# A change to a kernel

A Trainium2 kernel in Tile for eight cores. Each change is traced through the code before it is run; then its result is given, and at the end why.

## The inputs

From the reference program:

~~~python
kernel_name = 'mk_seq_postln_d2_jaxref_r4_eaa70e'
~~~

The reference program's inputs, by name, type and shape, before any split over the cores:

~~~text
L0_attn_x: bfloat16 [4, 1024, 256]
L0_attn_Wq: bfloat16 [256, 256]
L0_attn_bq: bfloat16 [256]
L0_attn_Wk: bfloat16 [256, 256]
L0_attn_bk: bfloat16 [256]
L0_attn_Wv: bfloat16 [256, 256]
L0_attn_bv: bfloat16 [256]
L0_attn_Wo: bfloat16 [256, 256]
L0_attn_bo: bfloat16 [256]
L0_ffn_w_gate: bfloat16 [8, 256]
L0_ffn_W1: bfloat16 [8, 256, 1024]
L0_ffn_b1: bfloat16 [8, 1024]
L0_ffn_W2: bfloat16 [8, 1024, 256]
L0_ffn_b2: bfloat16 [8, 256]
L1_attn_h_filter: bfloat16 [4, 256]
L1_attn_g_filter: bfloat16 [4, 256]
L1_attn_h_synth: bfloat16 [4, 256]
L1_attn_g_synth: bfloat16 [4, 256]
L1_attn_norm_gamma: bfloat16 [256]
L1_attn_norm_beta: bfloat16 [256]
L1_ffn_gate_w: bfloat16 [8, 256]
L1_ffn_w1: bfloat16 [8, 256, 256]
L1_ffn_b1: bfloat16 [8, 256]
L1_ffn_w2: bfloat16 [8, 256, 256]
L1_ffn_b2: bfloat16 [8, 256]
~~~

## The kernel

This version passes the check below.

~~~python
import numpy as np
from collections import deque
import ml_dtypes
from concourse import mybir
import concourse.bass as bass
A = mybir.ActivationFunctionType
OP = mybir.AluOpType
AX = mybir.AxisListType
f32 = mybir.dt.float32
bf = mybir.dt.bfloat16
u32 = mybir.dt.uint32
RG = [list(range(8))]
E_ = mybir.EngineType
def input_shard_spec():
    return {"L0_attn_x": (("core_a", "core_b"), None, None)}
def _consts():
    c = np.zeros((128, 4, 128), np.float32)
    c[:, 0, :] = np.eye(128)
    p = np.arange(128)
    c[:, 1, :] = (p[:, None] == (p[None, :] // 32) * 32 + 16)
    c[:, 2, :] = (p[:, None] // 16 == p[None, :] // 16)
    c[:, 3, 0:4] = (p[:, None] // 32 == p[None, 0:4]) & (p[:, None] % 32 < 16)
    c[:, 3, 32:33] = p[:, None] % 32 == 16
    return c.astype(ml_dtypes.bfloat16)
def kernel(tc, ins, outs):
    nc = tc.nc
    STAGE = 9
    cst_d = nc.inline_tensor(_consts(), name="cst")
    NC = 4
    m = np.zeros((2, 128, 2), np.float32)
    m[1, :, 0] = 1.0
    m[0, :, 1] = 1.0
    msk_d = nc.inline_tensor(m, name="msk")
    io_d = nc.inline_tensor(np.tile(np.arange(8, dtype=np.float32)[None, None, :], (128, 4, 1)), name="io8")
    pid = nc.partition_id()
    hb = pid % 2
    pair = pid // 2
    with tc.sbuf_pool(name="sb", bufs=1) as sb, tc.sbuf_pool(name="wk", bufs=3) as wk, tc.sbuf_pool(name="hp", bufs=4) as hpp, tc.sbuf_pool(name="w1p", bufs=3) as w1p, \
            tc.psum_pool(name="ps", bufs=2) as ps, tc.psum_pool(name="pso", bufs=2) as pso, tc.psum_pool(name="pss", bufs=2) as pss:
        def bank(dt=f32):
            return ps.tile([128, 512 if dt == f32 else 1024], dt, name="bank", tag="bank")
        def bank2(dt=f32):
            return pso.tile([128, 512 if dt == f32 else 1024], dt, name="bank2", tag="bank2")
        xs = sb.tile([128, 8, 256], bf, name="xs")
        xv = ins["L0_attn_x"]
        cst = sb.tile([128, NC, 128], bf, name="cst_sb")
        wn = {n: sb.tile([128, 2, 256], bf, name="w" + n) for n in "qkvo"}
        def load_w(n, eng):
            eng.dma_start(out=wn[n][:], in_=ins["L0_attn_W" + n][:, :].rearrange("(c p) i -> p c i", p=128))
        def load_x(k, off):
            nc.sync.dma_start(
                out=xs[:, 4 * k:4 * k + 4, :].rearrange("p (a b) d -> p a b d", a=2),
                in_=xv[0, bass.ds(off, 512), :].rearrange("(a p b) d -> p a b d", a=2, p=128, b=2))
        nc.scalar.dma_start(out=cst[:], in_=cst_d[:, :, :])
        ident, sel, bmask, hsum = (cst[:, i, :] for i in range(4))
        load_x(0, hb * 512)
        load_w("q", nc.scalar)
        rows = sb.tile([1, 5, 256], bf, name="rows")
        nc.sync.dma_start(out=rows[:, 3, :], in_=ins["L0_attn_bq"][None, :])
        load_w("k", nc.scalar)
        load_x(1, (1 - hb) * 512)
        load_w("v", nc.sync)
        nc.sync.dma_start(out=rows[:, 4, :], in_=ins["L0_attn_bv"][None, :])
        load_w("o", nc.sync)
        msk = sb.tile([128, 2], f32, name="msk_sb")
        nc.sync.dma_start(out=msk[:], in_=msk_d[bass.ds(hb, 1), :, :].rearrange("a p b -> p (a b)"))
        io8 = sb.tile([128, 4, 8], f32, name="io8_sb")
        nc.sync.dma_start(out=io8[:], in_=io_d[:, :, :])
        nc.sync.dma_start(out=rows[:, 0, :], in_=ins["L0_attn_bo"][None, :])
        nc.sync.dma_start(out=rows[:, 1, :], in_=ins["L1_attn_norm_gamma"][None, :])
        nc.sync.dma_start(out=rows[:, 2, :], in_=ins["L1_attn_norm_beta"][None, :])
        filt = sb.tile([16, 256], bf, name="filt")
        for i, n in enumerate(("h_filter", "g_filter", "h_synth", "g_synth")):
            nc.sync.dma_start(out=filt[4 * i:4 * i + 4, :], in_=ins["L1_attn_" + n][:, :])
        gates = sb.tile([8, 2, 256], bf, name="gates")
        nc.sync.dma_start(out=gates[:, 0, :], in_=ins["L0_ffn_w_gate"][:, :])
        nc.sync.dma_start(out=gates[:, 1, :], in_=ins["L1_ffn_gate_w"][:, :])
        fb1 = sb.tile([64, 128], bf, name="fb1")
        nc.sync.dma_start(out=fb1[:], in_=ins["L0_ffn_b1"][:, :].rearrange("e (c p) -> (e c) p", p=128))
        gb1 = sb.tile([8, 256], bf, name="gb1")
        nc.sync.dma_start(out=gb1[:], in_=ins["L1_ffn_b1"][:, :])
        fb2 = sb.tile([8, 256], bf, name="fb2")
        nc.sync.dma_start(out=fb2[:], in_=ins["L0_ffn_b2"][:, :])
        gb2 = sb.tile([8, 256], bf, name="gb2")
        nc.sync.dma_start(out=gb2[:], in_=ins["L1_ffn_b2"][:, :])
        W2 = sb.tile([128, 8, 8, 256], bf, name="W2")
        def load_w1(e):
            w = w1p.tile([128, 2, 1024], bf, name="w1")
            nc.sync.dma_start(out=w[:], in_=ins["L0_ffn_W1"][e].rearrange("(c p) f -> p c f", p=128))
            return w
        un = sb.tile([128, 2, 8, 2, 256], bf, name="un", tag="big")
        u1n, u2n = un[:, 0], un[:, 1]
        for e in range(0, 8, 2):
            nc.sync.dma_start(out=u1n[:, e:e + 2], in_=ins["L1_ffn_w1"][e:e + 2].rearrange("e (c p) f -> p e c f", p=128))
            nc.sync.dma_start(out=u2n[:, e:e + 2], in_=ins["L1_ffn_w2"][e:e + 2].rearrange("e (c p) f -> p e c f", p=128))
        for e in range(8):
            nc.sync.dma_start(out=W2[:, e], in_=ins["L0_ffn_W2"][e].rearrange("(c p) f -> p c f", p=128))
        WT = {}
        for n in "qk":
            WT[n] = sb.tile([128, 2, 16, 32], bf, name="WT" + n)
            nc.vector.memset(WT[n][:], 0.0)
        prow = sb.tile([1, 16, 32], bf, name="prow")
        nc.vector.memset(prow[:], 0.0)
        ones = sb.tile([128, 512], bf, name="ones")
        nc.vector.memset(ones[:], 1.0)
        mhalf = sb.tile([128, 4], f32, name="mhalf")
        nc.vector.memset(mhalf[:], -0.5)
        euler = sb.tile([128, 16], f32, name="euler")
        nc.vector.memset(euler[:], float(np.e))
        warm = sb.tile([128, 1], f32, name="warm")
        nc.scalar.activation(warm[:], mhalf[:, 0:1], A.Exp)
        vaug = sb.tile([128, 8, 16, 32], bf, name="vaug")
        nc.gpsimd.memset(vaug[:], 0.0)
        nc.gpsimd.memset(vaug[:, :, :, 16:17], 1.0)
        kcol = sb.tile([128, 1], f32, name="kcol")
        bqc = sb.tile([128, 4], f32, name="bqc")
        def wT_psum(w, bk):
            b = bk(bf)
            for c in range(2):
                for o in range(2):
                    nc.tensor.transpose(b[:, 256 * c + 128 * o:256 * c + 128 * o + 128], w[:, o, 128 * c:128 * c + 128], ident)
            return b
        xT = sb.tile([128, 2, 1024], bf, name="xT")
        def x_trans(k, act):
            for c in range(2):
                b = bank(bf)
                for t in range(4):
                    nc.tensor.transpose(b[:, 128 * t:128 * t + 128], xs[:, 4 * k + t, 128 * c:128 * c + 128], ident)
                (nc.scalar.copy if act and c == 0 else nc.vector.tensor_copy)(xT[:, c, 512 * k:512 * k + 512], b[:, 0:512])
        QT = sb.tile([128, 4, 512], bf, name="QT")
        KT = sb.tile([128, 4, 1024], bf, name="KT")
        def proj_q(g, extra=None):
            b = bank()
            for c in range(2):
                nc.tensor.matmul(b[:], lhsT=WT["q"][:, c, 4 * g:4 * g + 4, :].rearrange("p h d -> p (h d)"), rhs=xT[:, c, 0:512], start=c == 0, stop=c == 1 and extra is None)
            if extra is not None:
                nc.tensor.matmul(b[:], lhsT=extra[0], rhs=extra[1], start=False, stop=True)
            nc.vector.tensor_scalar(out=QT[:, g, :], in0=b[:], scalar1=bqc[:, g:g + 1], scalar2=None, op0=OP.add)
        def proj_k(g, hf, act=False):
            b = bank()
            for c in range(2):
                nc.tensor.matmul(b[:], lhsT=WT["k"][:, c, 4 * g:4 * g + 4, :].rearrange("p h d -> p (h d)"), rhs=xT[:, c, 512 * hf:512 * hf + 512], start=c == 0, stop=c == 1)
            if act:
                nc.scalar.activation(KT[:, g, 512 * hf:512 * hf + 512], b[:], A.Identity, bias=kcol[:])
            else:
                nc.vector.tensor_scalar(out=KT[:, g, 512 * hf:512 * hf + 512], in0=b[:], scalar1=kcol[:], scalar2=None, op0=OP.add)
        WvT = sb.tile([128, 2, 256], bf, name="WvT")
        def v_block(k2):
            b = bank()
            for i in range(2):
                for c in range(2):
                    nc.tensor.matmul(b[:, 256 * i:256 * i + 256], lhsT=xT[:, c, 128 * (2 * k2 + i):128 * (2 * k2 + i) + 128], rhs=WvT[:, c, :], start=c == 0, stop=c == 1)
            nc.vector.tensor_copy(vaug[:, 2 * k2:2 * k2 + 2, :, 0:16], b[:].rearrange("p (k h d) -> p k h d", k=2, h=16))
        on = [sb.tile([128, 2, 256], bf, name=f"on{hf}") for hf in range(2)]
        last_exp = [None]
        fill = deque()
        S_t, E_t, O_t = {}, {}, {}
        steps = [(hf, g, pr, k2) for hf in range(2) for g in range(4) for pr in range(2) for k2 in range(4)]
        def S(i):
            hf, g, pr, k2 = steps[i]
            s = S_t[i] = pss.tile([128, 2, 2, 256], f32, name="s")
            for kk in range(2):
                kt = 2 * k2 + kk
                for a in range(2):
                    j = 2 * pr + a
                    nc.tensor.matmul(s[:, a, kk, :], lhsT=KT[32 * j:32 * j + 17, g, 128 * kt:128 * kt + 128], rhs=QT[32 * j:32 * j + 17, g, 256 * hf:256 * hf + 256], start=True, stop=True, tile_position=(32 * j, 0))
        def E(i):
            e = E_t[i] = wk.tile([128, 2, 2, 256], bf, name="e")
            last_exp[0] = nc.scalar.activation(e[:], S_t.pop(i)[:], A.Exp, scale=0.25).ins
        def AV(i):
            hf, g, pr, k2 = steps[i]
            if i % 8 == 0:
                O_t[hf, g] = pso.tile([128, 256], f32, name="o_ps", tag="bank2")
            o_ps, e = O_t[hf, g], E_t.pop(i)
            for kk in range(2):
                kt = 2 * k2 + kk
                for a in range(2):
                    j = 2 * pr + a
                    nc.tensor.matmul(o_ps[32 * j:32 * j + 32, :], lhsT=vaug[:, kt, 4 * g + j, :], rhs=e[:, a, kk, :], start=kt == 0, stop=kt == 7, tile_position=(0, 32 * j))
            if i % 8 == 7:
                o_sb = wk.tile([128, 256], bf, name="o_sb")
                nc.vector.tensor_copy(o_sb[:], o_ps[:])
                fill.appendleft(light(normalise, hf, g, o_sb))
        def normalise(hf, g, o_sb):
            b = bank(bf)
            for t in range(2):
                nc.tensor.transpose(b[:, 128 * t:128 * t + 128], o_sb[:, 128 * t:128 * t + 128], ident)
            bv = b[:, 0:256].rearrange("p (t h d) -> p t h d", t=2, h=4)
            rc = wk.tile([128, 2, 4, 1], f32, name="rc")
            nc.vector.reciprocal(rc[:], bv[:, :, :, 16:17])
            nc.vector.tensor_tensor(out=on[hf][:, :, 64 * g:64 * g + 64].rearrange("p t (h d) -> p t h d", h=4), in0=bv[:, :, :, 0:16], in1=rc[:].to_broadcast([128, 2, 4, 16]), op=OP.mult)
        def keep_warm(n=1):
            b = bank()
            for _ in range(n):
                nc.tensor.matmul(b[:], lhsT=ones[:, 0:128], rhs=ones[:], start=True, stop=True)
        def light(fn, *a):
            def f():
                fn(*a)
            f.light = True
            return f
        def feed():
            if not fill:
                return keep_warm()
            f = fill.popleft()
            f()
            if getattr(f, "light", False):
                feed()
        def run(lo, hi):
            S(lo)
            S(lo + 1)
            for i in range(lo, hi):
                E(i)
                if i + 2 < hi:
                    S(i + 2)
                AV(i)
                feed()
        WoT = sb.tile([128, 2, 256], bf, name="WoT")
        brow = sb.tile([1, 256], bf, name="brow")
        bvc = sb.tile([128, 2], bf, name="bvc")
        def side_wo():
            b = wT_psum(wn["o"], bank)
            nc.vector.tensor_copy(WoT[:].rearrange("p c o -> p (c o)"), b[:, 0:512])
            b = bank()
            for c in range(2):
                nc.tensor.matmul(b[:, c:c + 1], lhsT=rows[:, 4, 128 * c:128 * c + 128], rhs=ones[0:1, 0:1], start=True, stop=True)
            nc.vector.tensor_copy(bvc[:], b[:, 0:2])
        def side_bo():
            b = bank()
            for c in range(2):
                nc.tensor.matmul(b[0:1, 0:256], lhsT=bvc[:, c:c + 1], rhs=WoT[:, c, :], start=c == 0, stop=c == 1)
            nc.vector.tensor_tensor(out=brow[:], in0=b[0:1, 0:256], in1=rows[:, 0, :], op=OP.add)
        gbt = sb.tile([128, 512], bf, name="gbt")
        def side_gb():
            b = bank()
            nc.tensor.matmul(b[:], lhsT=ones[0:1, 0:128], rhs=rows[:, 1:3, :].rearrange("p a b -> p (a b)"), start=True, stop=True)
            nc.vector.tensor_copy(gbt[:], b[:])
        gT = sb.tile([128, 2, 2, 8], bf, name="gT")
        fT = sb.tile([128, 2, 16], f32, name="fT")
        b1T = sb.tile([128, 64], f32, name="b1T")
        g1T = sb.tile([128, 2, 8], f32, name="g1T")
        fx = sb.tile([128, 2, 18], f32, name="fx")
        D = sb.tile([128, 2, 18, 128], bf, name="D")
        def side_small():
            b = bank(bf)
            for c in range(2):
                nc.tensor.transpose(b[:, 16 * c:16 * c + 16], filt[:, 128 * c:128 * c + 128], ident[0:16, 0:16])
                for i in range(2):
                    nc.tensor.transpose(b[:, 32 + 16 * c + 8 * i:40 + 16 * c + 8 * i], gates[:, i, 128 * c:128 * c + 128], ident[0:8, 0:8])
                nc.tensor.transpose(b[:, 64 + 8 * c:72 + 8 * c], gb1[:, 128 * c:128 * c + 128], ident[0:8, 0:8])
            nc.tensor.transpose(b[:, 128:192], fb1[:], ident[0:64, 0:64])
            nc.vector.tensor_copy(fT[:].rearrange("p c k -> p (c k)"), b[:, 0:32])
            nc.vector.tensor_copy(gT[:], b[:, 32:64].rearrange("p (c i e) -> p i c e", c=2, i=2))
            nc.vector.tensor_copy(g1T[:].rearrange("p c k -> p (c k)"), b[:, 64:80])
            nc.vector.tensor_copy(b1T[:], b[:, 128:192])
            nc.gpsimd.tensor_copy(fx[:, :, 0:8], fT[:, :, 0:8])
            for i in range(2):
                o, s0 = 8 + 5 * i, 8 + 4 * i
                nc.gpsimd.tensor_copy(fx[:, :, o:o + 1], fT[:, :, s0:s0 + 1])
                nc.gpsimd.tensor_copy(fx[:, :, o + 1:o + 2], fT[:, :, s0 + 3:s0 + 4])
                for q, (u, v) in enumerate(((1, 2), (0, 1), (2, 3))):
                    nc.gpsimd.tensor_tensor(out=fx[:, :, o + 2 + q:o + 3 + q], in0=fT[:, :, s0 + u:s0 + u + 1], in1=fT[:, :, s0 + v:s0 + v + 1], op=OP.add)
        def side_D(c, k0):
            for k in range(k0, k0 + 6):
                nc.vector.tensor_scalar(out=D[:, c, k, :], in0=ident, scalar1=fx[:, c, k:k + 1], scalar2=None, op0=OP.mult)
        u1T = sb.tile([128, 8, 2, 256], bf, name="u1T")
        u2T = sb.tile([128, 8, 2, 256], bf, name="u2T")
        def side_u(src, dst, e):
            b = bank(bf)
            for i in range(2):
                for hc in range(2):
                    for fc in range(2):
                        nc.tensor.transpose(b[:, 512 * i + 256 * hc + 128 * fc:][:, 0:128], src[:, e + i, fc, 128 * hc:128 * hc + 128], ident)
            nc.vector.tensor_copy(dst[:, e:e + 2].rearrange("p e c f -> p (e c f)"), b[:])
        def layernorm(src, mv, rs, ts, eps=1e-5):
            t0, n = ts[0], len(ts)
            for t in ts:
                st = wk.tile([128, 6], f32, name="st")
                nc.vector.bn_stats(st[:], src[:, t, :])
                nc.vector.bn_aggr(mv[:, t, :], st[:])
            nc.vector.tensor_scalar(out=rs[:, t0:t0 + n], in0=mv[:, t0:t0 + n, 1], scalar1=eps, scalar2=None, op0=OP.add)
            nc.gpsimd.tensor_tensor(out=rs[:, t0:t0 + n], in0=rs[:, t0:t0 + n], in1=mhalf[:, 0:n], op=OP.pow)
        def ln_tiles(tag):
            return [sb.tile([128, 2, 2], f32, name=f"mv{tag}{i}") for i in range(2)], [sb.tile([128, 2], f32, name=f"rs{tag}{i}") for i in range(2)]
        def ln_apply(dst, src, mv, rs, t):
            nc.vector.tensor_scalar(out=dst, in0=src, scalar1=mv[:, t, 0:1], scalar2=rs[:, t:t + 1], op0=OP.subtract, op1=OP.mult)
        def routing(xTt, gi, tag, n, pool_exp=False):
            b = bank()
            for t in range(n):
                for c in range(2):
                    nc.tensor.matmul(b[:, 8 * t:8 * t + 8], lhsT=xTt[:, c, 128 * t:128 * t + 128], rhs=gT[:, gi, c, :], start=c == 0, stop=c == 1)
            L = sb.tile([128, n, 8], f32, name="L" + tag)
            nc.vector.tensor_copy(L[:].rearrange("p t e -> p (t e)"), b[:, 0:8 * n])
            m8 = sb.tile([128, n, 8], f32, name="m8" + tag)
            ix = sb.tile([128, n, 8], u32, name="ix" + tag)
            for t in range(n):
                nc.vector.max(m8[:, t, :], L[:, t, :])
            for t in range(n):
                nc.vector.max_index(ix[:, t, :], m8[:, t, :], L[:, t, :])
            ixf = sb.tile([128, n, 2], f32, name="ixf" + tag)
            nc.vector.tensor_copy(ixf[:], ix[:, :, 0:2])
            oh = sb.tile([128, 2, n, 8], f32, name="oh" + tag)
            for i in range(2):
                nc.vector.tensor_tensor(out=oh[:, i], in0=io8[:, 0:n], in1=ixf[:, :, i:i + 1].to_broadcast([128, n, 8]), op=OP.is_equal)
            mk = sb.tile([128, n, 8], f32, name="mk" + tag)
            nc.vector.tensor_tensor(out=mk[:], in0=oh[:, 0], in1=oh[:, 1], op=OP.add)
            d = sb.tile([128, n, 8], f32, name="d" + tag)
            nc.vector.tensor_tensor(out=d[:], in0=L[:], in1=m8[:, :, 0:1].to_broadcast([128, n, 8]), op=OP.subtract)
            if pool_exp:
                nc.gpsimd.tensor_tensor(out=d[:].rearrange("p t e -> p (t e)"), in0=euler[:], in1=d[:].rearrange("p t e -> p (t e)"), op=OP.pow)
            else:
                nc.scalar.activation(d[:], d[:], A.Exp)
            z = sb.tile([128, n], f32, name="z" + tag)
            nc.vector.reduce_sum(z[:], d[:], axis=AX.X)
            nc.vector.reciprocal(z[:], z[:])
            nc.vector.tensor_tensor(out=d[:], in0=d[:], in1=mk[:], op=OP.mult)
            cw = sb.tile([128, n, 8], f32, name="cw" + tag)
            nc.vector.tensor_tensor(out=cw[:], in0=d[:], in1=z[:].unsqueeze(2).to_broadcast([128, n, 8]), op=OP.mult)
            return cw, mk
        def bias_term(cw, b2row, resid, acc, tag, n):
            cb = sb.tile([128, n, 8], bf, name="cb" + tag)
            nc.vector.tensor_copy(cb[:], cw[:])
            b = bank(bf)
            for t in range(n):
                nc.tensor.transpose(b[0:8, 128 * t:128 * t + 128], cb[:, t, :], ident)
            cT = sb.tile([8, 128 * n], bf, name="cT" + tag)
            nc.vector.tensor_copy(cT[:], b[0:8, 0:128 * n])
            for t2 in range(n // 2):
                b = bank()
                for i in range(2):
                    t = 2 * t2 + i
                    nc.tensor.matmul(b[:, 256 * i:256 * i + 256], lhsT=cT[:, 128 * t:128 * t + 128], rhs=b2row[:], start=True, stop=True)
                nc.vector.tensor_tensor(out=acc[:, 2 * t2:2 * t2 + 2, :].rearrange("p t d -> p (t d)"), in0=b[:], in1=resid[:, 2 * t2:2 * t2 + 2, :].rearrange("p t d -> p (t d)"), op=OP.add)
        x1 = [sb.tile([128, 2, 256], bf, name=f"x1{hf}") for hf in range(2)]
        x1T = [sb.tile([128, 2, 256], bf, name=f"x1T{hf}") for hf in range(2)]
        acc = [sb.tile([128, 2, 256], f32, name=f"acc{hf}") for hf in range(2)]
        cws = {}
        onT = [sb.tile([128, 2, 256], bf, name=f"onT{hf}") for hf in range(2)]
        t1 = [sb.tile([128, 2, 256], f32, name=f"t1{hf}") for hf in range(2)]
        mva = [sb.tile([128, 2, 2], f32, name=f"mva{hf}") for hf in range(2)]
        rsa = [sb.tile([128, 2], f32, name=f"rsa{hf}") for hf in range(2)]
        def pa1(hf):
            b = bank(bf)
            for c in range(2):
                for t in range(2):
                    nc.tensor.transpose(b[:, 256 * c + 128 * t:256 * c + 128 * t + 128], on[hf][:, t, 128 * c:128 * c + 128], ident)
            nc.vector.tensor_copy(onT[hf][:].rearrange("p c t -> p (c t)"), b[:, 0:512])
        def pa2(hf):
            b = bank()
            for t in range(2):
                for c in range(2):
                    nc.tensor.matmul(b[:, 256 * t:256 * t + 256], lhsT=onT[hf][:, c, 128 * t:128 * t + 128], rhs=WoT[:, c, :], start=c == 0, stop=False)
                nc.tensor.matmul(b[:, 256 * t:256 * t + 256], lhsT=ones[0:1, 0:128], rhs=brow[:], start=False, stop=True)
            nc.vector.tensor_tensor(out=t1[hf][:].rearrange("p t d -> p (t d)"), in0=b[:], in1=xs[:, 2 * hf:2 * hf + 2, :].rearrange("p t d -> p (t d)"), op=OP.add)
            layernorm(t1[hf], mva[hf], rsa[hf], (0, 1))
        def pa3(hf):
            for t in range(2):
                ln_apply(x1[hf][:, t, :], t1[hf][:, t, :], mva[hf], rsa[hf], t)
        def pa4(hf):
            b = bank(bf)
            for c in range(2):
                for t in range(2):
                    nc.tensor.transpose(b[:, 256 * c + 128 * t:256 * c + 128 * t + 128], x1[hf][:, t, 128 * c:128 * c + 128], ident)
            nc.vector.tensor_copy(x1T[hf][:].rearrange("p c t -> p (c t)"), b[:, 0:512])
        def route1(hf):
            cws[hf], _ = routing(x1T[hf], 0, f"a{hf}", 2, pool_exp=True)
        def route2(hf):
            bias_term(cws[hf], fb2, x1[hf], acc[hf], f"a{hf}", 2)
        def w1_block(hf, w1, e, f2, h):
            b = bank()
            for i in range(2):
                f = 2 * f2 + i
                for c in range(2):
                    nc.tensor.matmul(b[:, 256 * i:256 * i + 256], lhsT=w1[:, c, 128 * f:128 * f + 128], rhs=x1T[hf][:, c, :], start=c == 0, stop=c == 1)
            bias = b1T[:, 8 * e + 2 * f2:8 * e + 2 * f2 + 2].unsqueeze(2).to_broadcast([128, 2, 256])
            nc.vector.tensor_tensor(out=h[:, 2 * f2:2 * f2 + 2, :], in0=b[:].rearrange("p (f t) -> p f t", f=2), in1=bias, op=OP.add)
        def w1_B(e, h):
            w1 = load_w1(e)
            for f2 in range(4):
                w1_block(1, w1, e, f2, h)
        def gelu(h):
            nc.scalar.activation(h, h, A.Gelu)
        def w2_half(hf, e, h):
            y = pss.tile([128, 2, 512], f32, name="y", tag="s")
            for t in range(2):
                for f in range(8):
                    nc.tensor.matmul(y[:, t, 0:256], lhsT=h[:, f, 128 * t:128 * t + 128], rhs=W2[:, e, f, :], start=f == 0, stop=f == 7)
                nc.vector.scalar_tensor_tensor(out=acc[hf][:, t, :], in0=y[:, t, 0:256], scalar=cws[hf][:, t, e:e + 1], in1=acc[hf][:, t, :], op0=OP.mult, op1=OP.add)
        x2 = sb.tile([128, 4, 256], bf, name="x2")
        x2T = sb.tile([128, 2, 2, 272], bf, name="x2T")
        mvb = [sb.tile([128, 2, 2], f32, name=f"mvb{hf}") for hf in range(2)]
        rsb = [sb.tile([128, 2], f32, name=f"rsb{hf}") for hf in range(2)]
        def pf1(hf):
            layernorm(acc[hf], mvb[hf], rsb[hf], (0, 1))
        def pf2(hf):
            for t in range(2):
                ln_apply(x2[:, 2 * hf + t, :], acc[hf][:, t, :], mvb[hf], rsb[hf], t)
        def pf3(hf):
            b = bank(bf)
            for c in range(2):
                for t in range(2):
                    nc.tensor.transpose(b[:, 256 * c + 128 * t:256 * c + 128 * t + 128], x2[:, 2 * hf + t, 128 * c:128 * c + 128], ident)
            nc.vector.tensor_copy(x2T[:, :, :, 8 + 128 * hf:136 + 128 * hf], b[:, 0:512].rearrange("p (c b i) -> p c b i", c=2, b=2))
        def htiles(tag, name, n):
            t = sb.tile([128, n, 8, 256], bf, name=name, tag=tag)
            return [t[:, i] for i in range(n)]
        with tc.manual_schedule(engines={E_.PE, E_.Activation, E_.DVE}):
            keep_warm(12)
            nc.vector.tensor_copy(kcol[:], hsum[:, 32:33])
            b = wT_psum(wn["q"], bank2)
            nc.scalar.copy(WT["q"][:, :, :, 0:16], b[:, 0:512].rearrange("p (c h d) -> p c h d", c=2, h=16))
            x_trans(0, True)
            nc.vector.tensor_copy(prow[:, :, 0:16], rows[:, 3, :].rearrange("p (h d) -> p h d", h=16))
            b = wT_psum(wn["k"], bank2)
            nc.vector.tensor_copy(WT["k"][:, :, :, 0:16], b[:, 0:512].rearrange("p (c h d) -> p c h d", c=2, h=16))
            b = bank2()
            for g in range(4):
                nc.tensor.matmul(b[:, g:g + 1], lhsT=prow[:, 4 * g:4 * g + 4, :].rearrange("p h d -> p (h d)"), rhs=ones[0:1, 0:1], start=True, stop=True)
            nc.scalar.copy(bqc[:], b[:, 0:4])
            keep_warm(2)
            proj_q(0)
            proj_k(0, 0, act=True)
            x_trans(1, False)
            proj_k(0, 1)
            b = wT_psum(wn["v"], bank2)
            nc.vector.tensor_copy(WvT[:].rearrange("p c o -> p (c o)"), b[:, 0:512])
            v_block(0)
            for k2 in range(1, 4):
                fill.append(lambda k2=k2: v_block(k2))
            for g in range(1, 4):
                fill.append(lambda g=g: proj_q(g))
                fill.append(lambda g=g: proj_k(g, 0))
                fill.append(lambda g=g: proj_k(g, 1))
            fill += [light(side_wo), light(side_bo), light(side_small), light(side_gb)]
            for c in range(2):
                for k0 in (0, 6, 12):
                    fill.append(light(side_D, c, k0))
                    fill.append(keep_warm)
            run(0, 32)
            while fill:
                fill.popleft()()
            us = [lambda src=src, dst=dst, e=e: side_u(src, dst, e) for src, dst in ((u1n, u1T), (u2n, u2T)) for e in range(0, 8, 2)]
            for p in (pa1, pa2, None, pa3, pa4, route1):
                if p:
                    fill.append(light(p, 0))
                fill.append(us.pop(0))
            fill += us
            hA = [hpp.tile([128, 8, 256], bf, name=f"hA{e}", tag="h")[:] for e in range(4)]
            w1A = {}
            def w1a(e, f2):
                if f2 == 0:
                    w1A[e] = load_w1(e)
                    if e == 4:
                        hA.extend(htiles("big", "hA4", 4))
                w1_block(0, w1A[e], e, f2, hA[e])
                if (e, f2) == (1, 0):
                    route2(0)
            for e in range(8):
                for f2 in range(4):
                    fill.append(lambda e=e, f2=f2: w1a(e, f2))
            run(32, 64)
            gelu(hA[0])
            late = deque([lambda: pa1(1), lambda: pa2(1), lambda: None, lambda: pa3(1), lambda: pa4(1), lambda: route1(1), lambda: None, lambda: route2(1)])
            def one_late():
                if late:
                    late.popleft()()
            while fill:
                f = fill.popleft()
                f()
                if not getattr(f, "light", False):
                    one_late()
            hB = htiles("KT", "hB0", 2) + htiles("vaug", "hB2", 2)
            gelu(hA[1])
            for e in range(3):
                w2_half(0, e, hA[e])
                if e + 2 < 8:
                    gelu(hA[e + 2])
                one_late()
                one_late()
            while late:
                one_late()
            for k in range(8):
                if k >= 4:
                    hB.append(hpp.tile([128, 8, 256], bf, name=f"hB{k}", tag="h")[:])
                w1_B(k, hB[k])
                if k < 5:
                    w2_half(0, 3 + k, hA[3 + k])
                else:
                    w2_half(1, k - 5, hB[k - 5])
                if k + 5 < 8:
                    gelu(hA[k + 5])
                gelu(hB[k])
                if k == 4:
                    pf1(0)
                if k == 5:
                    pf2(0)
                if k == 6:
                    pf3(0)
            for e in range(3, 8):
                w2_half(1, e, hB[e])
            pf1(1)
            pf2(1)
            pf3(1)
        final = x2
        if STAGE >= 3:
            ed = sb.tile([128, 2, 4, 8], bf, name="ed")
            edg = sb.tile([128, 8, 64], bf, name="edg")
            nc.vector.tensor_copy(ed[:, 0].rearrange("p (c b) i -> p c b i", c=2), x2T[:, :, :, 8:16])
            nc.vector.tensor_copy(ed[:, 1].rearrange("p (c b) i -> p c b i", c=2), x2T[:, :, :, 256:264])
            with tc.collective(replica_groups=RG, shared_outs=[edg[:]], sems=1) as cc:
                (recv,) = cc.sems
                cc.remote_dma_broadcast_einops(edg[:], ed[:].rearrange("p s k i -> p (s k i)"), remote_sem=recv, repeat="R p f -> S p R f")
                cc.wait_inc(recv, 16, acquire=[edg[:]])
            eo = sb.tile([128, 2, 64], bf, name="eo")
            nc.vector.tensor_copy(eo[:], edg[:].rearrange("p (q m) f -> p q m f", m=2)[:, bass.ds(pair, 1), :, :].rearrange("p a m f -> p (a m) f"))
            ev = eo[:].rearrange("p m (s k i) -> p m s k i", s=2, k=4)
            x2k = x2T[:].rearrange("p c b i -> p (c b) i")
            nc.vector.tensor_scalar(out=x2k[:, :, 0:8], in0=ev[:, 0, 1], scalar1=msk[:, 0:1], scalar2=None, op0=OP.mult)
            nc.vector.tensor_scalar(out=x2k[:, :, 264:272], in0=ev[:, 1, 0], scalar1=msk[:, 1:2], scalar2=None, op0=OP.mult)
            def edges(t, nl, r0):
                nc.vector.tensor_scalar(out=t[:, :, 0:nl], in0=t[:, :, 0:nl], scalar1=msk[:, 0:1], scalar2=None, op0=OP.mult)
                nc.vector.tensor_scalar(out=t[:, :, r0:], in0=t[:, :, r0:], scalar1=msk[:, 1:2], scalar2=None, op0=OP.mult)
            l1T = sb.tile([128, 2, 264], bf, name="l1T")
            h1T = sb.tile([128, 2, 258], bf, name="h1T")
            for dst, k0, i0, n in ((l1T, 0, -3, 264), (h1T, 4, -1, 258)):
                for c in range(2):
                    b = bank()
                    for k, (par, sh) in enumerate(((1, -1), (0, 0), (1, 0), (0, 1))):
                        st = 8 + i0 + sh
                        nc.tensor.matmul(b[:, 0:n], lhsT=D[:, c, k0 + k, :], rhs=x2T[:, c, par, st:st + n], start=k == 0, stop=k == 3)
                    nc.vector.tensor_copy(dst[:, c, :], b[:, 0:n])
            edges(l1T, 3, 259)
            edges(h1T, 1, 257)
            l2T = sb.tile([128, 2, 131], bf, name="l2T")
            h2T = sb.tile([128, 2, 131], bf, name="h2T")
            lev = l1T[:].rearrange("p c (i b) -> p c b i", b=2)
            for dst, k0 in ((l2T, 0), (h2T, 4)):
                b = bank()
                for c in range(2):
                    for k in range(4):
                        nc.tensor.matmul(b[:, 131 * c:131 * c + 131], lhsT=D[:, c, k0 + k, :], rhs=lev[:, c, k % 2, k // 2:k // 2 + 131], start=k == 0, stop=k == 3)
                nc.vector.tensor_copy(dst[:].rearrange("p c i -> p (c i)"), b[:, 0:262])
            edges(h2T, 1, 129)
            qm = sb.tile([128, 2, 131], f32, name="qm")
            qT = sb.tile([128, 2, 131], bf, name="qT")
            nc.vector.tensor_scalar(out=qm[:], in0=l2T[:], scalar1=0.0, scalar2=None, op0=OP.min)
            nc.scalar.activation(qm[:], qm[:], A.Exp)
            nc.vector.scalar_tensor_tensor(out=qT[:], in0=l2T[:], scalar=0.0, in1=qm[:], op0=OP.max, op1=OP.add)
            b = bank(bf)
            for c in range(2):
                nc.tensor.transpose(b[:, 128 * c:128 * c + 128], l2T[:, c, 1:129], ident)
                nc.tensor.transpose(b[:, 256 + 128 * c:256 + 128 * c + 128], qT[:, c, 1:129], ident)
            vn = sb.tile([128, 2, 129], bf, name="vn")
            qn = sb.tile([128, 256], bf, name="qn")
            nc.gpsimd.memset(vn[:, :, 128:129], 1.0)
            nc.vector.tensor_copy(qn[:], b[:, 256:512])
            nc.vector.tensor_copy(vn[:, :, 0:128], b[:, 0:256].rearrange("p (c i) -> p c i", c=2))
            kv = sb.tile([128, 2, 129], bf, name="kv")
            b = bank()
            for c in range(2):
                nc.tensor.matmul(b[:, 129 * c:129 * c + 129], lhsT=qn[:, 128 * c:128 * c + 128], rhs=vn[:, c, :], start=True, stop=True)
            bv_ = b[:, 0:258].rearrange("p (c i) -> p c i", c=2)
            nc.vector.tensor_tensor(out=kv[:, :, 0:128], in0=bv_[:, :, 0:128], in1=bmask.unsqueeze(1).to_broadcast([128, 2, 128]), op=OP.mult)
            nc.vector.tensor_copy(kv[:, :, 128:129], bv_[:, :, 128:129])
            kvg = sb.tile([128, 8, 258], bf, name="kvg")
            with tc.collective(replica_groups=RG, shared_outs=[kvg[:]], sems=1) as cc:
                (recv,) = cc.sems
                cc.remote_dma_broadcast_einops(kvg[:], kv[:].rearrange("p c i -> p (c i)"), remote_sem=recv, repeat="R p f -> S p R f")
                cc.wait_inc(recv, 16, acquire=[kvg[:]])
            kvo = sb.tile([128, 2, 2, 129], bf, name="kvo")
            nc.vector.tensor_copy(kvo[:].rearrange("p m c i -> p m (c i)"), kvg[:].rearrange("p (q m) f -> p q m f", m=2)[:, bass.ds(pair, 1), :, :].rearrange("p a m f -> p (a m) f"))
            zs = sb.tile([128, 2], f32, name="zs")
            nc.vector.tensor_tensor(out=zs[:], in0=kvo[:, 0, :, 128], in1=kvo[:, 1, :, 128], op=OP.add)
            zb = sb.tile([128, 2, 128], bf, name="zb")
            for c in range(2):
                nc.vector.tensor_scalar(out=zb[:, c, :], in0=bmask, scalar1=zs[:, c:c + 1], scalar2=None, op0=OP.mult)
            bn_ = bank()
            bd = bank2()
            for c in range(2):
                nc.tensor.matmul(bn_[:, 131 * c:131 * c + 131], lhsT=kvo[:, 0, c, 0:128], rhs=qT[:, c, :], start=True, stop=False)
                nc.tensor.matmul(bn_[:, 131 * c:131 * c + 131], lhsT=kvo[:, 1, c, 0:128], rhs=qT[:, c, :], start=False, stop=True)
                nc.tensor.matmul(bd[:, 131 * c:131 * c + 131], lhsT=zb[:, c, :], rhs=qT[:, c, :], start=True, stop=True)
            den = sb.tile([128, 262], f32, name="den")
            nc.vector.tensor_scalar(out=den[:], in0=bd[:, 0:262], scalar1=1e-6, scalar2=None, op0=OP.add)
            aT = sb.tile([128, 2, 131], bf, name="aT")
            nc.vector.reciprocal(den[:], den[:])
            nc.vector.tensor_tensor(out=aT[:].rearrange("p c i -> p (c i)"), in0=bn_[:, 0:262], in1=den[:], op=OP.mult)
            edges(aT, 1, 129)
            s2T = sb.tile([128, 2, 258], bf, name="s2T")
            be, bo_ = bank(), bank2()
            for c in range(2):
                seq_e = [(8 + 5 * i + k, src, sh) for i, src in ((1, h2T), (0, aT)) for k, sh in ((0, 0), (2, 1), (1, 2))]
                seq_o = [(8 + 5 * i + k, src, sh) for i, src in ((1, h2T), (0, aT)) for k, sh in ((3, 0), (4, 1))]
                for dst, seq in ((be, seq_e), (bo_, seq_o)):
                    for q, (k, src, sh) in enumerate(seq):
                        nc.tensor.matmul(dst[:, 129 * c:129 * c + 129], lhsT=D[:, c, k, :], rhs=src[:, c, sh:sh + 129], start=q == 0, stop=q == len(seq) - 1)
            s2v = s2T[:].rearrange("p c (i b) -> p c b i", b=2)
            nc.vector.tensor_copy(s2v[:, :, 1, :], be[:, 0:258].rearrange("p (c i) -> p c i", c=2))
            nc.vector.tensor_copy(s2v[:, :, 0, :], bo_[:, 0:258].rearrange("p (c i) -> p c i", c=2))
            edges(s2T, 1, 257)
            t3 = sb.tile([128, 4, 256], f32, name="t3", tag="xT")
            for hh in range(2):
                for par in range(2):
                    b = bank()
                    for c in range(2):
                        taps = ((0, 0), (2, 1), (1, 2)) if par == 0 else ((3, 1), (4, 2))
                        seq = [(x2T[:, c, par, 8 + 128 * hh:136 + 128 * hh], ident)]
                        seq += [(src[:, c, 128 * hh + sh:128 * hh + sh + 128], D[:, c, 8 + 5 * i + k, :]) for i, src in ((1, h1T), (0, s2T)) for k, sh in taps]
                        for q, (l, r) in enumerate(seq):
                            nc.tensor.matmul(b[:, 128 * c:128 * c + 128], lhsT=l, rhs=r, start=q == 0, stop=q == len(seq) - 1)
                    nc.vector.tensor_copy(t3[:, 2 * hh + par, :], b[:, 0:256])
            mv, rs = sb.tile([128, 4, 2], f32, name="mv3"), sb.tile([128, 4], f32, name="rs3")
            layernorm(t3, mv, rs, range(4))
            for t in range(4):
                ln_apply(t3[:, t, :], t3[:, t, :], mv, rs, t)
                nc.vector.tensor_tensor(out=t3[:, t, :], in0=t3[:, t, :], in1=gbt[:, 0:256], op=OP.mult)
                nc.vector.tensor_tensor(out=t3[:, t, :], in0=t3[:, t, :], in1=gbt[:, 256:512], op=OP.add)
                nc.vector.tensor_tensor(out=t3[:, t, :], in0=t3[:, t, :], in1=x2[:, t, :], op=OP.add)
            mv, rs = sb.tile([128, 4, 2], f32, name="mv4"), sb.tile([128, 4], f32, name="rs4")
            layernorm(t3, mv, rs, range(4))
            x3 = sb.tile([128, 4, 256], bf, name="x3", tag="wop")
            for t in range(4):
                ln_apply(x3[:, t, :], t3[:, t, :], mv, rs, t)
            final = x3
        if STAGE >= 4:
            x3T = sb.tile([128, 2, 512], bf, name="x3T", tag="WTq")
            for c in range(2):
                b = bank(bf)
                for t in range(4):
                    nc.tensor.transpose(b[:, 128 * t:128 * t + 128], x3[:, t, 128 * c:128 * c + 128], ident)
                nc.vector.tensor_copy(x3T[:, c, :], b[:, 0:512])
            cw, mk = routing(x3T, 1, "b", 4)
            mkb = sb.tile([128, 4, 8], bf, name="mkbf")
            nc.vector.tensor_copy(mkb[:], mk[:])
            b = bank()
            for t in range(4):
                nc.tensor.matmul(b[:, 0:8], lhsT=ones[:, 0:128], rhs=mkb[:, t, :], start=t == 0, stop=t == 3)
            cnt = sb.tile([128, 8], f32, name="cnt")
            nc.vector.tensor_copy(cnt[:], b[:, 0:8])
            cng = sb.tile([128, 8, 8], f32, name="cng")
            with tc.collective(replica_groups=RG, shared_outs=[cng[:]], sems=1) as cc:
                (recv,) = cc.sems
                cc.remote_dma_broadcast_einops(cng[:], cnt[:], remote_sem=recv, repeat="R p f -> S p R f")
                cc.wait_inc(recv, 16, acquire=[cng[:]])
            tot = sb.tile([128, 8], f32, name="tot")
            nc.vector.reduce_sum(tot[:], cng[:].rearrange("p r e -> p e r"), axis=AX.X)
            nc.vector.tensor_scalar(out=tot[:], in0=tot[:], scalar1=640.5, scalar2=None, op0=OP.is_lt)
            nc.vector.tensor_tensor(out=cw[:], in0=cw[:], in1=tot[:].unsqueeze(1).to_broadcast([128, 4, 8]), op=OP.mult)
            acc2 = sb.tile([128, 4, 256], f32, name="acc2", tag="QT")
            bias_term(cw, gb2, x3, acc2, "b", 4)
            for e in range(8):
                hT = hpp.tile([128, 4, 512], bf, name="hT", tag="h")
                for f in range(2):
                    b = bank()
                    for c in range(2):
                        nc.tensor.matmul(b[:], lhsT=u1T[:, e, c, 128 * f:128 * f + 128], rhs=x3T[:, c, :], start=c == 0, stop=c == 1)
                    nc.scalar.activation(hT[:, f, :], b[:], A.Silu, bias=g1T[:, f, e:e + 1])
                for t2 in range(2):
                    y = pss.tile([128, 2, 512], f32, name="s")
                    for i in range(2):
                        t = 2 * t2 + i
                        for f in range(2):
                            nc.tensor.matmul(y[:, i, 0:256], lhsT=hT[:, f, 128 * t:128 * t + 128], rhs=u2T[:, e, f, :], start=f == 0, stop=f == 1)
                        nc.vector.scalar_tensor_tensor(out=acc2[:, t, :], in0=y[:, i, 0:256], scalar=cw[:, t, e:e + 1], in1=acc2[:, t, :], op0=OP.mult, op1=OP.add)
            mv, rs = sb.tile([128, 4, 2], f32, name="mv5"), sb.tile([128, 4], f32, name="rs5")
            layernorm(acc2, mv, rs, range(4))
            x4 = sb.tile([128, 4, 256], bf, name="x4", tag="WTk")
            for t in range(4):
                ln_apply(x4[:, t, :], acc2[:, t, :], mv, rs, t)
            final = x4
        every = sb.tile([128, 8, 1024], bf, name="every", tag="big")
        with tc.collective(replica_groups=RG, shared_outs=[every[:]], sems=1) as cc:
            (recv,) = cc.sems
            cc.remote_dma_broadcast_einops(every[:], final[:].rearrange("p t d -> p (t d)"), remote_sem=recv, repeat="R p f -> S p R f")
            cc.wait_inc(recv, 16, acquire=[every[:]])
        ov = outs[0].rearrange("q (s a p b) d -> (q s) p a b d", s=2, a=2, p=128, b=2)
        for r in range(8):
            (nc.sync if r % 2 else nc.scalar).dma_start(out=ov[r], in_=every[:, r, :].rearrange("p (a b d) -> p a b d", a=2, b=2))
~~~

## The check

Each version is built for the chip and then run in the instruction-level simulator with its race detector on. The run must end, and the outputs must be finite and agree with the reference within bounds. A version can fail by a data race, a semaphore race, a deadlock, NaN or inf, wrong values, a read of memory that it has not written, or a refusal by the build. The simulator fills memory that was never written with NaN and refuses most reads of bytes that still belong to an earlier tile. Tile gives a tile its slot at its first write; tiles of one tag take their slots in the order in which the code first writes them, while other ready work may be reordered; a deadlock over slots is found when the kernel is built. The race detector takes semaphore waits and drains, with what follows from them, as order. Queue order serves between TensorE's matmuls and transposes, except in the row-tile case below; on another engine it does not order a compute instruction's write after an earlier compute instruction's read, whatever the distance. It also counts as data races, when nothing orders them, two engines on one PSUM bank and 32-partition quadrant, reads included; two matmuls from different row tiles of one tiling mode into one bank and quadrant; and two Pool instructions in which different Q7 cores both read or both write the same 16 partitions, the cores being counted from each operand's start partition. A wait on an engine's compute instruction covers its earlier compute instructions. Most reads of SBUF or PSUM bytes last written under another tensor's name are refused, padding included.

## Change 1, to the kernel above

~~~diff
--- before.py
+++ after.py
@@ -155,28 +155,22 @@
         last_exp = [None]
         fill = deque()
         S_t, E_t, O_t = {}, {}, {}
-        steps = [(hf, g, pr, k2) for hf in range(2) for g in range(4) for pr in range(2) for k2 in range(4)]
+        steps = [(hf, g, kt) for hf in range(2) for g in range(4) for kt in range(8)]
         def S(i):
-            hf, g, pr, k2 = steps[i]
-            s = S_t[i] = pss.tile([128, 2, 2, 256], f32, name="s")
-            for kk in range(2):
-                kt = 2 * k2 + kk
-                for a in range(2):
-                    j = 2 * pr + a
-                    nc.tensor.matmul(s[:, a, kk, :], lhsT=KT[32 * j:32 * j + 17, g, 128 * kt:128 * kt + 128], rhs=QT[32 * j:32 * j + 17, g, 256 * hf:256 * hf + 256], start=True, stop=True, tile_position=(32 * j, 0))
+            hf, g, kt = steps[i]
+            s = S_t[i] = pss.tile([128, 4, 256], f32, name="s")
+            for j in (0, 2, 1, 3):
+                nc.tensor.matmul(s[:, j, :], lhsT=KT[32 * j:32 * j + 17, g, 128 * kt:128 * kt + 128], rhs=QT[32 * j:32 * j + 17, g, 256 * hf:256 * hf + 256], start=True, stop=True, tile_position=(32 * j, 0))
         def E(i):
-            e = E_t[i] = wk.tile([128, 2, 2, 256], bf, name="e")
+            e = E_t[i] = wk.tile([128, 4, 256], bf, name="e")
             last_exp[0] = nc.scalar.activation(e[:], S_t.pop(i)[:], A.Exp, scale=0.25).ins
         def AV(i):
-            hf, g, pr, k2 = steps[i]
-            if i % 8 == 0:
+            hf, g, kt = steps[i]
+            if kt == 0:
                 O_t[hf, g] = pso.tile([128, 256], f32, name="o_ps", tag="bank2")
             o_ps, e = O_t[hf, g], E_t.pop(i)
-            for kk in range(2):
-                kt = 2 * k2 + kk
-                for a in range(2):
-                    j = 2 * pr + a
-                    nc.tensor.matmul(o_ps[32 * j:32 * j + 32, :], lhsT=vaug[:, kt, 4 * g + j, :], rhs=e[:, a, kk, :], start=kt == 0, stop=kt == 7, tile_position=(0, 32 * j))
+            for j in range(4):
+                nc.tensor.matmul(o_ps[32 * j:32 * j + 32, :], lhsT=vaug[:, kt, 4 * g + j, :], rhs=e[:, j, :], start=kt == 0, stop=kt == 7, tile_position=(0, 32 * j))
             if i % 8 == 7:
                 o_sb = wk.tile([128, 256], bf, name="o_sb")
                 nc.vector.tensor_copy(o_sb[:], o_ps[:])
@@ -189,7 +183,7 @@
             rc = wk.tile([128, 2, 4, 1], f32, name="rc")
             nc.vector.reciprocal(rc[:], bv[:, :, :, 16:17])
             nc.vector.tensor_tensor(out=on[hf][:, :, 64 * g:64 * g + 64].rearrange("p t (h d) -> p t h d", h=4), in0=bv[:, :, :, 0:16], in1=rc[:].to_broadcast([128, 2, 4, 16]), op=OP.mult)
-        def keep_warm(n=1):
+        def keep_warm(n=2):
             b = bank()
             for _ in range(n):
                 nc.tensor.matmul(b[:], lhsT=ones[:, 0:128], rhs=ones[:], start=True, stop=True)
@@ -424,7 +418,8 @@
             b = wT_psum(wn["v"], bank2)
             nc.vector.tensor_copy(WvT[:].rearrange("p c o -> p (c o)"), b[:, 0:512])
             v_block(0)
-            for k2 in range(1, 4):
+            v_block(1)
+            for k2 in range(2, 4):
                 fill.append(lambda k2=k2: v_block(k2))
             for g in range(1, 4):
                 fill.append(lambda g=g: proj_q(g))
~~~

### Trace

1. The diff, hunk by hunk.
 - `steps` becomes `(hf, g, kt)`: 2 x 4 x 8 = 64 entries, as before (2 x 4 x 2 x 4 = 64).
 - `S(i)`: tile `s` becomes `[128, 4, 256]` f32 in pool `pss`, with four matmuls for heads `j in (0, 2, 1, 3)` and one key tile `kt`.
 - `E(i)`: tile `e` becomes `[128, 4, 256]` bf in pool `wk`.
 - `AV(i)`: `o_ps` is created at `kt == 0`, with four matmuls, one per head.
 - `keep_warm` default `n` goes from 1 to 2, through tag `bank`.
 - Prologue: `v_block(1)` moves out of `fill`; the fill range starts at 2.

2. Loop indices. The old index had `g` changing every 8 steps (2 `pr` x 4 `k2`), and the new one also every 8 (`kt` 0..7). `run(0, 32)` covers `hf = 0` and `run(32, 64)` covers `hf = 1` in both versions. At i = 0 the step is (0, 0, 0), at i = 13 it is (0, 1, 5), and at i = 63 it is (1, 3, 7). `if i % 8 == 7` therefore falls on `kt == 7`, where `stop=kt == 7` holds, so the copy of `o_ps` reads a finished sum. This closes.

3. Are the projections ready when used? The prologue finishes `proj_q(0)`, `proj_k(0, 0, act=True)` and `proj_k(0, 1)`, so `KT[:, 0, :]` is whole before `S(0)`. `v_block(0)` and `v_block(1)` write `vaug` for kt 0..3. `feed()` after `AV(0)` runs `v_block(2)` (kt 4, 5) and after `AV(1)` runs `v_block(3)` (kt 6, 7). `AV(4)` is the first to need kt 4.
 - Then `proj_q(1)`, `proj_k(1, 0)` and `proj_k(1, 1)` run at feeds 2, 3 and 4. `S(8)` is issued at i = 6. Group 2 is fed at 5, 6 and 7, before `S(16)` at i = 14. Group 3 is fed at 8 to 10; the light `normalise` put at the front at i = 7 recurses into the next item and so costs no trip. All writes precede their reads in code order.
 - Without the hoist, kt 2 and 3 would still have been written at feed 0; the hoist only gives margin. This closes.

4. Sizes. `s` was 2 x 2 x 256 x 4 = 4096 bytes per partition, and is now 4 x 256 x 4 = 4096. That is two 2 KiB banks, matching tag `s` of `y` at `[128, 2, 512]`. PSUM holds 2 slots x 2 banks, plus 2 `bank` and 2 `bank2`: 8 banks. `e` is 2048 bytes before and after. Space is unchanged.

5. Which bank does each score matmul write? Old: `s[:, a, kk, :]` starts at byte 2048a + 1024kk, so bank `a` received only head `j = 2 * pr + a`, once for each `kk`. Both writes of a bank came from the same row tile, at `tile_position=(32 * j, 0)`.
 - New: `s[:, j, :]` starts at byte 1024j. Heads 0 and 1 fall in the first bank (bytes 0 and 1024), heads 2 and 3 in the second (2048 and 3072).
 - The operands start at partition `32 * j` with 17 rows, so the row tiles are 0, 32, 64 and 96. The output is 128 partitions (lhsT has 128 columns), so every matmul writes all four quadrants.
 - Thus j = 0 (row tile 0) and j = 1 (row tile 32) write one bank and all its quadrants. j = 2 (row tile 64) and j = 3 (row tile 96) write the other.

6. Does anything order j = 0 before j = 1? The issue order is 0, 2, 1, 3, with one matmul to the other bank between them. That is queue order on TensorE. The Trainium skill's PSUM page quotes AWS that different row tiles cannot access the same PSUM bank at the same time and that software must synchronise them. It also reports a measured collision or wrong sums when two row tiles of one tiling mode do so. The check says queue order serves on TensorE except across row tiles.
 - Could a semaphore wait supply the order? Between the two matmuls the code issues only j = 2. Nothing consumes s between them: the sole reader is `nc.scalar.activation(e[:], S_t.pop(i)[:], A.Exp, scale=0.25)`, issued in `E(i)` after all four.
 - Any wait for the slot concerns the exp of step i - 2, which lies before j = 0 of this step. It says nothing of j = 0 being done when j = 1 starts. Tile gives two TensorE instructions only queue order.
 - Does the tensor engine page save it by MATMULs completing in program order? That page speaks of start and end order, not of exclusion; small row-tile matmuls start about 4 ns apart and run concurrently, so with N = 256 the j = 0 writes are still running when j = 1 begins. The columns differ (0..255 and 256..511 of the bank), but the rule goes by bank and quadrant, not by address. The suspicion stands: an unordered access pair at `S(0)`, repeated in every step.

7. Does `start=True` add a wrong value? Each `start` clears the written bits of the bank, but every score matmul is a single-shot group with `stop=True` and nothing accumulates on it later. Data written by j = 0 stays when j = 1 clears bits. No value fault arises there.

8. `AV`: heads write `o_ps[32 * j:32 * j + 32, :]` at `tile_position=(0, 32 * j)`. These are column tiles in different quadrants, with K = 128 rows, so no row tile differs. `start=kt == 0` clears only its own quadrant. The accumulations over kt are one quadrant each, in queue order. `e[:, j, :]` matches the layout of `s[:, j, :]` through the exp. This closes.

9. `S(i + 2)` against `E(i)`: `pss` has 2 slots, so step i + 2 takes the slot of step i once the exp has released it. ACT and PE are ordered by Tile's semaphores there. `S(i + 1)` lies in other banks. No deadlock arises from this, since `E(i)` precedes `S(i + 2)` in the code.

10. `keep_warm(n=2)`: both matmuls write the whole of `b` from the full array, the same row tile, with `start=True`. `ones` is memset before. `keep_warm(12)` and `keep_warm(2)` were already of this kind. Used without an argument, it only lengthens. This closes.

11. Weighing. Index, fill, size and accumulation checks close. The score tile now places heads 0 and 1, and likewise 2 and 3, from different row tiles in one PSUM bank and the same quadrants, with only queue order between them. It is met in the first `S(0)` and on every schedule. The values themselves would otherwise be right. The forecast is a data race of the PSUM bank kind.

Verdict before the run: it fails with a data race (chance of passing: 4 in 100).

### Result

The version failed with a data race.

~~~text
concourse.bass_interp.WorkerRaceCondition: Worker process crashed during simulation: 1 (exit code 1), 2 (exit code 1), 3 (exit code 1), 4 (exit code 1), 5 (exit code 1), 6 (exit code 1), 7 (exit code 1), 8 (exit code 1)
Worker 1 raised bass_rust.PsumBankConflict: PSUM bank conflict (core 0): PE WRITE(s_328) and the earlier PE WRITE(s_328) both use PSUM bank 4, partitions 0-31, and nothing orders them: the earlier instruction is PE instruction #122 and engine PE is only synchronized with PE instructions through #104. PSUM collision: two Tensor Engine matmuls from different row tiles (stationary operands at SBUF partitions 0 and 32, tiling mode 32x128) write the same PSUM bank quadrant (partitions 0-127 and 0-127) without ordering. The PE array runs different row tiles of one tiling mode concurrently; on trn2 t [cut]
Prior Instruction I-329 :  PE Matmult out=[dt.float32@s_328_set:[[1024, 128], [1, 256]]] in=[dt.bfloat16@QT_199_set:[[2048, 17], [1, 256]], dt.bfloat16@KT_200_set:[[4096, 17], [1, 128]]] start_tensor_calc=True stop_tensor_calc=True tile_size=(32, 128) tile_position=(0, 0) ldweights=False  layer=timed_kernel
Current Instruction I-331 :  PE Matmult out=[dt.float32@s_328_set+256:[[1024, 128], [1, 256]]] in=[dt.bfloat16@QT_199_set+65536:[[2048, 17], [1, 256]], dt.bfloat16@KT_200_set+131072:[[4096, 17], [1, 128]]] start_tensor_calc=True stop_tensor_calc=True tile_size=(32, 128) tile_position=(32, 0) ldweights=False  layer=timed_kernel
Prior Instruction Traceback:
File "kernel.py", line 433, in kernel
run(0, 32)
File "kernel.py", line 203, in run
S(lo)
File "kernel.py", line 163, in S
nc.tensor.matmul(s[:, j, :], lhsT=KT[32 * j:32 * j + 17, g, 128 * kt:128 * kt + 128], rhs=QT[32 * j:32 * j + 17, g, 256 * hf:256 * hf + 256], start=True, stop=True, tile_position=(32 * j, 0
~~~

## Trying a fix

Steps 5 and 6 already found this fault. Instructions I-329 and I-331 are j = 0 and j = 1 of the first `S`, row tiles 0 and 32, both in `s_328`, bank 4; PE is synchronized with itself only through #104, before #122. Heads 2 and 3 repeat the slip.

~~~diff
--- before.py
+++ after.py
@@ -157,12 +157,20 @@
         S_t, E_t, O_t = {}, {}, {}
         steps = [(hf, g, kt) for hf in range(2) for g in range(4) for kt in range(8)]
+        def score_heads(i, s, u):
+            hf, g, kt = steps[i]
+            for j in (u, u + 2):
+                nc.tensor.matmul(s[:, j, :], lhsT=KT[32 * j:32 * j + 17, g, 128 * kt:128 * kt + 128], rhs=QT[32 * j:32 * j + 17, g, 256 * hf:256 * hf + 256], start=True, stop=True, tile_position=(32 * j, 0))
         def S(i):
-            hf, g, kt = steps[i]
             s = S_t[i] = pss.tile([128, 4, 256], f32, name="s")
-            for j in (0, 2, 1, 3):
-                nc.tensor.matmul(s[:, j, :], lhsT=KT[32 * j:32 * j + 17, g, 128 * kt:128 * kt + 128], rhs=QT[32 * j:32 * j + 17, g, 256 * hf:256 * hf + 256], start=True, stop=True, tile_position=(32 * j, 0))
+            score_heads(i, s, 0)
         def E(i):
             e = E_t[i] = wk.tile([128, 4, 256], bf, name="e")
-            last_exp[0] = nc.scalar.activation(e[:], S_t.pop(i)[:], A.Exp, scale=0.25).ins
+            s = S_t.pop(i)
+            sv = s[:].rearrange("p (b u) c -> p u b c", u=2)
+            ev = e[:].rearrange("p (b u) c -> p u b c", u=2)
+            for u in range(2):
+                if u == 1:
+                    score_heads(i, s, 1)
+                last_exp[0] = nc.scalar.activation(ev[:, u], sv[:, u], A.Exp, scale=0.25).ins
         def AV(i):
             hf, g, kt = steps[i]
~~~

Heads 0 and 2 use separate banks. Their exp waits for both; Tile's bank rule makes heads 1 and 3 wait for that exp, which orders the row tiles through ScalarE. PSUM and `e` sizes stay. `S(i + 2)` still follows both exps of step i, so two slots suffice. The risk is that the wait is tracked by bytes rather than by bank, or that a strided view is refused. Every step keeps one key tile and four heads. Chance of passing: 85 in 100.

The patched version passed the check.

The run confirms that the split scores, with an exp between the two pairs of heads, pass the race detector; the patched version was not run on a chip. The patch cures the fault: j = 1 and j = 3 now wait behind a ScalarE read. It gives up one exp over all four heads, and the overlap between the two pairs. The bank layout in `S` is the other place to mend. The hoist and `keep_warm(n=2)` were not tested alone.

## Why change 1 failed

The rule is in the message and on the Trainium skill's PSUM page: different row tiles of one tiling mode may not write one bank and quadrant unordered, and TensorE's queue is no such order. In the passing kernel `s[:, a, kk, :]` gave bank `a` to one head per step, so both writes of a bank came from one row tile.

On a chip the fault is real too: that page measured error 1004 at 4 or more fp32 columns per matmul, and each matmul here writes 256.

The trace in hindsight. The forecast was right. Steps 5 and 6 decided it, and they hold. The first run also settles the doubt whether interleaving j = 2 orders the pair: it does not. The trace named no second fault. That run ended at the first pair; the pair j = 2 and j = 3, and the steps after the first `S`, were not reached in the failing version. The patched version ran them all, with an exp between the two pairs, and passed, so no second fault was hidden behind the first in the lines it kept.

To carry over. When a change re-lays the PSUM tile that row-tiled matmuls write, compute which 2 KiB bank each head's byte offset falls in: two row tiles of one tiling mode in one bank and quadrant need a real wait or an explicit drain between them, and issuing another tile's matmul in between is neither.
